# A change to a kernel

A Trainium2 kernel in Tile for eight cores. Each change is traced through the code before it is run; then its result is given, and at the end why.

## The inputs

From the reference program:

~~~python
kernel_name = 'mk_hybrid_d1_jaxref_r4_0144c8'
~~~

The reference program's inputs, by name, type and shape, before any split over the cores:

~~~text
L0_attn_a_x: bfloat16 [8, 1024, 256]
L0_attn_a_W_qkv: bfloat16 [768, 256]
L0_attn_a_b_qkv: bfloat16 [768]
L0_attn_a_W_o: bfloat16 [256, 256]
L0_attn_a_b_o: bfloat16 [256]
L0_attn_b_W_qkv: bfloat16 [256, 768]
L0_attn_b_W_out: bfloat16 [256, 256]
L0_attn_b_b_out: bfloat16 [256]
L0_ffn_w_gate: bfloat16 [704, 256]
L0_ffn_w_up: bfloat16 [704, 256]
L0_ffn_w_down: bfloat16 [256, 704]
~~~

## The kernel

This version passes the check below.

~~~python
import heapq
import numpy as np
import ml_dtypes
import concourse.bass as bass
from concourse import mybir
from contextlib import ExitStack
A = mybir.AluOpType
F = mybir.ActivationFunctionType
D = mybir.dt
AX = mybir.AxisListType
BF = ml_dtypes.bfloat16
NT = 8
NEG = -1e30
LAG = 8
FLAG_AT = 14.0
DEN_LO, DEN_HI = 1e-26, 1e30
FLOOR = 1e-12 * 16384.0
def input_shard_spec():
    return {"L0_attn_a_x": (("core_a", "core_b", "hbm"), None, None)}
def _tables():
    p = np.arange(128)
    parts = {}
    parts["ident"] = np.eye(128)
    g = p % 64 == 0
    ok_prev = (p[:, None] > p[None, :]) | g[:, None] | g[None, :]
    parts["prev"] = np.where(ok_prev, 0.0, NEG)
    parts["qprev"] = parts["prev"].T
    parts["qdiag"] = np.where(p[None, :] <= p[:, None], 0.0, NEG)
    parts["qfar"] = np.where(g[:, None] | g[None, :], 0.0, NEG)
    inv = 1.0 / 10000.0 ** (np.arange(8, dtype=np.float32) / np.float32(8))
    ang = np.arange(1024, dtype=np.float32)[None, :] * inv[(p % 16) // 2][:, None].astype(np.float32)
    parts["cos"] = np.cos(ang.astype(np.float64))
    parts["sin"] = np.sin(ang.astype(np.float64))
    hh = p // 16
    parts["hm"] = np.repeat((hh[:, None] == np.arange(8)[None, :]).astype(float)[:, :, None], 2, axis=2).reshape(128, 16)
    m = np.arange(32)
    parts["selq"] = ((p[None, :] == 64 * (m % 2)[:, None])).astype(float)
    gm = (m // 2)[:, None] == np.arange(16)[None, :]
    parts["gm"] = np.repeat(gm.astype(float)[:, :, None], 17, axis=2).reshape(32, 272)
    for c in range(2):
        parts["hsel%d" % c] = (np.arange(16)[:, None] == (8 * c + (p % 16) // 2)[None, :]).astype(float)
    parts = {k: np.concatenate([a, np.zeros((128 - a.shape[0], a.shape[1]))]) for k, a in parts.items()}
    off, o = {}, 0
    for k, v in parts.items():
        off[k] = (o, v.shape[1])
        o += v.shape[1]
    tab = np.concatenate(list(parts.values()), axis=1).astype(BF)
    f = np.zeros((128, 8), np.float32)
    f[:, 0] = (hh % 2 == 0)
    f[:, 1] = (hh % 2 == 1)
    f[:, 2] = np.where(g, -30000.0, 0.0)
    f[:, 3] = -0.5
    f[:, 4] = 0.5
    return tab, off, f
def kernel(tc, ins, outs):
    nc = tc.nc
    v, g, s, t = nc.vector, nc.gpsimd, nc.scalar, nc.tensor
    bf, f32, f16, u16 = D.bfloat16, D.float32, D.float16, D.uint16
    tabnp, off, fnp = _tables()
    tabd = nc.inline_tensor(tabnp)
    fd = nc.inline_tensor(fnp)
    groups = [list(range(8))]
    with ExitStack() as es:
        cst = es.enter_context(tc.sbuf_pool(name="cst", bufs=1))
        wk = es.enter_context(tc.sbuf_pool(name="wk", bufs=2))
        pp = es.enter_context(tc.sbuf_pool(name="pp", bufs=8))
        psS = es.enter_context(tc.psum_pool(name="psS", bufs=3))
        psO = es.enter_context(tc.psum_pool(name="psO", bufs=1))
        psF = es.enter_context(tc.psum_pool(name="psF", bufs=2))
        psA = es.enter_context(tc.psum_pool(name="psA", bufs=2))
        pid = nc.sync.partition_id()
        tab = cst.tile([128, tabnp.shape[1]], bf, name="tab")
        ftab = cst.tile([128, 8], f32, name="ftab")
        X = cst.tile([128, NT, 256], bf, name="X")
        xv = ins["L0_attn_a_x"][0].rearrange("(i p) d -> p i d", p=128)
        setup = cst.tile([128, 4480], bf, name="setup")
        gqf = setup[:]
        wqkv_a = gqf[:, 0:1536].rearrange("p (a b) -> p a b", b=256)
        wo_a = gqf[:, 1536:2048].rearrange("p (a b) -> p a b", b=256)
        wgu_s = gqf[0:88, 2048:2560].rearrange("p (a b) -> p a b", b=256)
        wdn_s = gqf[0:32, 2560:3264]
        wq = gqf[0:88, 3264:3776].rearrange("p (a b) -> p a b", b=256)
        wd = gqf[0:32, 3776:4480]
        brow = cst.tile([128, 512], bf, name="brow")
        bvc = cst.tile([128, 2], bf, name="bvc")
        boa = cst.tile([1, 256], bf, name="boa")
        bob = cst.tile([128, 256], bf, name="bob")
        ba = cst.tile([128, 256], bf, name="ba")
        e0 = cst.tile([128, 128], bf, name="e0")
        v.memset(brow[:], 0.0)
        v.memset(bob[:], 0.0)
        v.memset(ba[:], 0.0)
        v.memset(e0[:], 0.0)
        v.memset(e0[0:1], 1.0)
        wqkv_b = cst.tile([128, 2, 768], bf, name="wqkv_b")
        wout_b = cst.tile([128, 2, 256], bf, name="wout_b")
        def T(name):
            o, n = off[name]
            return tab[:, o:o + n]
        ident = T("ident")
        nc.sync.dma_start(out=X[:, 0:2], in_=xv[:, 0:2])
        nc.scalar.dma_start(out=tab[:, 0:128], in_=tabd[:, 0:128])
        nc.sync.dma_start(out=wqkv_a[:], in_=ins["L0_attn_a_W_qkv"][:].rearrange("(c p) k -> p c k", p=128))
        nc.scalar.dma_start(out=ftab[:], in_=fd[:, :])
        bq = ins["L0_attn_a_b_qkv"]
        nc.scalar.dma_start(out=brow[0:1], in_=bq[0:512].unsqueeze(0))
        nc.scalar.dma_start(out=wo_a[:], in_=ins["L0_attn_a_W_o"][:].rearrange("(c p) k -> p c k", p=128))
        for k, nm in enumerate(("gate", "up")):
            src = ins["L0_ffn_w_" + nm][:].rearrange("(b j) k -> j b k", j=16)
            for jj in range(2):
                nc.sync.dma_start(out=wgu_s[44 * jj:44 * jj + 44, k, :], in_=src[bass.ds(pid * 2 + jj, 1), :, :])
        src = ins["L0_ffn_w_down"][:].rearrange("(b j) k -> j b k", j=16)
        for jj in range(2):
            nc.sync.dma_start(out=wdn_s[16 * jj:16 * jj + 16, :], in_=src[bass.ds(pid * 2 + jj, 1), :, :])
        nc.scalar.dma_start(out=bvc[:], in_=bq[512:768].rearrange("(c p) -> p c", p=128))
        nc.scalar.dma_start(out=boa[:], in_=ins["L0_attn_a_b_o"][:].unsqueeze(0))
        nc.sync.dma_start(out=X[:, 2:8], in_=xv[:, 2:8])
        wbs = ins["L0_attn_b_W_qkv"][:].rearrange("(b c j) n -> c j b n", c=2, j=8)
        for c in range(2):
            nc.sync.dma_start(out=wqkv_b[:, c], in_=wbs[c])
        nc.sync.dma_start(out=tab[:, 128:], in_=tabd[:, 128:])
        nc.sync.dma_start(out=wout_b[:], in_=ins["L0_attn_b_W_out"][:].rearrange("(c p) k -> p c k", p=128))
        nc.sync.dma_start(out=bob[0:1], in_=ins["L0_attn_b_b_out"][:].unsqueeze(0))
        every = cst.tile([128, NT, 8, 256], bf, name="every")
        WA = cst.tile([128, 8, 544], bf, name="WA")
        wqkvT = cst.tile([128, 2, 768], bf, name="wqkvT")
        woT = cst.tile([128, 2, 256], bf, name="woT")
        def pmA(shape, dt):
            return psA.tile(shape, dt, name="mA", tag="mA")
        pmB = pmA
        def pmF(shape, dt):
            return psF.tile(shape, dt, name="mF", tag="mF")
        def tr_weights(src, nch, dst):
            for c in range(2):
                for b in range(0, nch, 6):
                    n = min(6, nch - b)
                    ps = pmF([128, 1024], bf)
                    for q in range(n):
                        t.transpose(ps[:, 128 * q:128 * q + 128], src[:, b + q, 128 * c:128 * c + 128], ident)
                    nc.any.tensor_copy(dst[:, c, 128 * b:128 * (b + n)], ps[:, :128 * n])
        Va = cst.tile([128, NT, 16, 17], bf, name="Va")
        Vb = cst.tile([128, NT, 16, 17], bf, name="Vb")
        Ka = cst.tile([128, NT, 2, 128], bf, name="Ka")
        QmA = [cst.tile([128, 2, 8, 128], bf, name="QmA%d" % k) for k in range(2)]
        QmB = [cst.tile([128, 2, 8, 128], bf, name="QmB%d" % k) for k in range(2)]
        og = cst.tile([128, 272], bf, name="og")
        QKG = cst.tile([128, 4, NT, 16], bf, name="QKG")
        QKB = cst.tile([128, NT, 4, 128], bf, name="QKB")
        VG = cst.tile([128, 2, 8, 17], bf, name="VG")
        wsw = cst.tile([128, 2, 512], bf, name="wsw")
        def quant(dst, src, nb, P, k6, key, vj, rstd=None):
            am = wk.tile([128, nb], f32, name="am" + key)
            s2 = wk.tile([128, nb], f32, name="s2" + key)
            rs = wk.tile([128, nb], bf, name="rs" + key)
            sb = wk.tile([128, nb], bf, name="sb" + key)
            v16 = wk.tile([128, nb * 16], f16, name="v16" + key)
            v.tensor_reduce(am[:P], src, axis=AX.X, op=A.max, apply_absolute_value=True)
            if rstd is None:
                v.tensor_scalar(s2[:P], am[:P], 16384.0 / 6.0, 1e-12 * 16384.0 / k6, op0=A.mult, op1=A.max)
                g.tensor_scalar(sb[:P], am[:P], k6 * 16384.0 / 6.0, 1e-12 * 16384.0, op0=A.mult, op1=A.max)
            else:
                v.tensor_scalar(s2[:P], am[:P], 16384.0 / 6.0, rstd[1], op0=A.mult, op1=A.max)
                v.tensor_scalar(sb[:P], s2[:P], rstd[0], FLOOR, op0=A.mult, op1=A.mult)
            with nc.allow_low_precision(reason="bf16 block scales"):
                v.reciprocal(rs[:P], s2[:P])
            if vj:
                vv = v16[:P].rearrange("p (j b) -> p j b", b=nb)
                sj, dj = src.rearrange("p b j -> p j b"), dst.rearrange("p b j -> p j b")
                rb, sbb = rs[:P].unsqueeze(1).to_broadcast([P, 16, nb]), sb[:P].unsqueeze(1).to_broadcast([P, 16, nb])
            else:
                vv = v16[:P].rearrange("p (b j) -> p b j", j=16)
                sj, dj = src, dst
                rb, sbb = rs[:P].unsqueeze(2).to_broadcast([P, nb, 16]), sb[:P].unsqueeze(2).to_broadcast([P, nb, 16])
            yield 0.9
            v.tensor_tensor(vv, sj, rb, op=A.mult)
            vb = v16[:P].bitcast(u16)
            v.tensor_scalar(vb, vb, 255.0, None, op0=A.add)
            yield 0.8
            v.tensor_scalar(vb, vb, 0xFE00, None, op0=A.bitwise_and)
            v.tensor_tensor(dj, vv, sbb, op=A.mult)
            yield 0.8
        def run(gen):
            for _ in gen:
                pass
        share = cst.tile([128, 544], bf, name="share")
        def prep_ffn():
            for k in range(2):
                run(quant(wq[:, k].rearrange("p (j b) -> p b j", b=16),
                          wgu_s[:, k].rearrange("p (b j) -> p b j", j=16), 16, 88, 1.0, "x2", False))
            ps = pmF([128, 1024], bf)
            for k in range(2):
                for kc in range(2):
                    q = 2 * k + kc
                    t.transpose(ps[:, 88 * q:88 * q + 88], wq[:, k, 128 * kc:128 * kc + 128], ident[:88, :88])
            nc.any.tensor_copy(share[:, 0:352], ps[:, 0:352])
            run(quant(wd[:].rearrange("p (j b) -> p b j", b=44), wdn_s[:].rearrange("p (b j) -> p b j", j=16), 44, 32, 1.0, "h2", False))
            ps = pmF([128, 1024], bf)
            for kc in range(6):
                P = 128 if kc < 5 else 64
                t.transpose(ps[:P, 32 * kc:32 * kc + 32], wd[:, 128 * kc:128 * kc + P], ident[:32, :32])
            nc.any.tensor_copy(share[:, 352:512], ps[:, 0:160])
            nc.any.tensor_copy(share[0:64, 512:544], ps[0:64, 160:192])
            g.memset(share[64:128, 512:544], 0.0)
        def wgu_rhs(k, c, hf):
            o = 176 * k + 88 * c
            return WA[:, 4 * hf:4 * hf + 4, o:o + 88]
        def wdn_rhs(kc, P, natural):
            w = WA[:P, :, 352 + 32 * kc:352 + 32 * kc + 32]
            if natural:
                return w.rearrange("p r (two b) -> p b r two", b=16)
            return w
        def perm(ap):
            return ap.rearrange("p (b j) -> p j b", j=16)
        def ln_stats(x, key):
            st = wk.tile([128, 6], f32, name="st" + key)
            mv = wk.tile([128, 2], f32, name="mv" + key)
            rr = wk.tile([128, 2], f32, name="rr" + key)
            v.bn_stats(st[:], x)
            v.bn_aggr(mv[:], st[:])
            n = 2 if key[0] == "f" else 1
            v.tensor_scalar(mv[:, 1:2], mv[:, 1:2], 1e-5, None, op0=A.add)
            g.tensor_tensor(rr[:, 0:n], mv[:, 1:2].to_broadcast([128, n]), ftab[:, 3:3 + n], op=A.pow)
            return mv, rr
        def transpose2(src, key, pm):
            ps = pm([128, 1024], bf)
            for c in range(2):
                t.transpose(ps[:, 128 * c:128 * c + 128], src[:, 128 * c:128 * c + 128], ident)
            xT = wk.tile([128, 2, 128], bf, name="xT" + key)
            nc.any.tensor_copy(xT[:].rearrange("p a b -> p (a b)"), ps[:, 0:256])
            return xT
        pend = []
        def pop():
            pend.pop(0)()
        def attn_block(j, Qm, Kt, Vt, O, mask, first, last):
            for r in range(4):
                c, hh = r // 2, 4 * (r % 2)
                S = psS.tile([128, 4, 128], f32, name="S")
                if mask == "prev":
                    t.matmul(S[:], ident, T("prev").unsqueeze(1).to_broadcast([128, 4, 128]), start=True, stop=False)
                t.matmul(S[:], Kt(j, c), Qm[:, c, hh:hh + 4, :], start=(mask != "prev"), stop=not safe[0])
                if safe[0]:
                    t.matmul(S[:], e0[:], Mrow[:, 512 * r:512 * r + 512].rearrange("p (a b) -> p a b", b=128), start=False, stop=True)
                P = pp.tile([128, 4, 128], bf, name="P")
                s.activation(P[:].rearrange("p a b -> p (a b)"), S[:].rearrange("p a b -> p (a b)"), F.Exp, scale=0.25)
                if mask == "diag":
                    g.affine_select(out=P[:], in_=P[:], pattern=[[0, 4], [1, 128]], base=0, channel_multiplier=-1,
                                    compare_op=A.is_ge, fill=0.0)
                def mm2(P=P, r=r):
                    for q in range(4):
                        h = 4 * r + q
                        t.matmul(O[:, h, :], P[:, q, :], Vt[:, j, h, :], start=(first and h == 0), stop=last, skip_group_check=True)
                yield 0.5
                pend.append(mm2)
                while len(pend) > 4:
                    pop()
        def diag_q(Qm, Q, both=False):
            for h in range(8):
                (nc.scalar if both and h % 2 else nc.sync).dma_start(out=Qm[16 * h:16 * h + 16, :, h, :], in_=Q[16 * h:16 * h + 16])
        RC = cst.tile([128, 2 * NT, 16], f32, name="RC")
        safe = [False]
        Mrow = gqf[:, 0:2048]
        def max_pass(Qm, tiles):
            nch = (len(tiles) + 3) // 4
            mx = wk.tile([128, 16, 2], f32, name="mx")
            if nch == 1:
                v.memset(mx[:, :, 1], NEG)
            for h in range(16):
                for ch in range(nch):
                    part = tiles[4 * ch:4 * ch + 4]
                    n = len(part)
                    S = psS.tile([128, 4, 128], f32, name="S")
                    for k, (kt, mask) in enumerate(part):
                        if mask is not None:
                            t.matmul(S[:, k, :], ident, T(mask), start=True, stop=False)
                        t.matmul(S[:, k, :], Qm[:, h // 8, h % 8, :], kt(h // 8), start=(mask is None), stop=True)
                    v.tensor_reduce(mx[:, h, ch:ch + 1], S[:, 0:n, :].rearrange("p a b -> p (a b)"), axis=AX.X, op=A.max)
            m1 = wk.tile([128, 16], f32, name="mxm")
            v.tensor_tensor(m1[:], mx[:, :, 0], mx[:, :, 1], op=A.max)
            nm = wk.tile([128, 16], bf, name="nm")
            v.tensor_scalar(nm[:], m1[:], -1.0, None, op0=A.mult)
            ps = pmA([128, 1024], bf)
            t.transpose(ps[0:16, 0:128], nm[:], ident)
            MT = wk.tile([16, 128], bf, name="MT")
            v.tensor_copy(MT[:], ps[0:16, 0:128])
            for h in range(16):
                nc.sync.dma_start(out=Mrow[0:1, 128 * h:128 * h + 128], in_=MT[h:h + 1, :])
            return MT
        def norm(O, key, idx):
            rc = RC[:, idx, :]
            v.reciprocal(rc, O[:, :, 16])
            on = wk.tile([128, 16, 16], bf, name="on" + key, bufs=8)
            v.tensor_tensor(on[:], O[:, :, 0:16], rc.unsqueeze(2).to_broadcast([128, 16, 16]), op=A.mult)
            return on
        def finish_attn(on, wT, bias, xres, dst, key, pm):
            yield 0.8
            oT = transpose2(on[:].rearrange("p a b -> p (a b)"), "o" + key, pm)
            yield 0.8
            ps = pm([128, 512], f32)
            o = ps[:, 0:256]
            t.matmul(o, e0[:], perm(bias[:]), start=True, stop=False)
            t.matmul(o, ident, xres, start=False, stop=False)
            for c in range(2):
                t.matmul(o, oT[:, c], perm(wT[:, c, :]), start=False, stop=(c == 1))
            nc.any.tensor_copy(dst[:], o)
            yield 0.8
        lastxn = [None]
        def A_prep(i):
            xn = wk.tile([128, 256], bf, name="xna")
            mv, rr = ln_stats(X[:, i, :], "a")
            lastxn[0] = v.tensor_scalar(xn[:], X[:, i, :], mv[:, 0:1], rr[:, 0:1], op0=A.subtract, op1=A.mult)
            xT = transpose2(xn[:], "a", pmA)
            Q = wk.tile([128, 2, 128], bf, name="Qa")
            ps = pmA([128, 512], f32)
            for m in range(4):
                o = ps[:, 128 * m:128 * m + 128]
                if m < 2:
                    t.matmul(o, brow[:, 128 * m:128 * m + 128], e0[:], start=True, stop=False)
                for c in range(2):
                    t.matmul(o, wqkvT[:, c, 128 * m:128 * m + 128], xT[:, c], start=(m >= 2 and c == 0), stop=(c == 1))
            nc.any.tensor_copy(Q[:].rearrange("p a b -> p (a b)"), ps[:, 0:256])
            diag_q(QmA[i % 2], Q, i == 0)
            Q2 = QmA[i % 2]
            nc.any.tensor_copy(Ka[:, i].rearrange("p a b -> p (a b)"), ps[:, 256:512])
            ps = pmA([128, 512], f32)
            for c in range(2):
                t.matmul(ps[:, 0:256], xT[:, c], wqkvT[:, c, 512:768], start=(c == 0), stop=(c == 1))
            nc.any.tensor_copy(Va[:, i, :, 0:16], ps[:, 0:256].rearrange("p (h d) -> p h d", d=16))
            Q2a[i] = Q2
        Q2a = {}
        def A_job(i, done):
            if safe[0]:
                max_pass(Q2a[i], [((lambda c, j=j: Ka[:, j, c, :]), "qdiag" if j == i else None) for j in range(i + 1)])
            O = psO.tile([128, 16, 17], f32, name="O")
            for k, j in enumerate([i] + list(range(i))):
                yield from attn_block(j, Q2a[i], lambda j, c: Ka[:, j, c, :], Va, O, "diag" if j == i else None, k == 0, k == i)
                if k == 0 and i + 1 < NT:
                    A_prep(i + 1)
            pend.append(lambda: done(norm(O, "a", i)))
        def F_stage(x1, dst, last, key, act_u):
            mv, rr = ln_stats(x1[:], "f" + key)
            xc = wk.tile([128, 256], bf, name="xc" + key)
            v.tensor_scalar(xc[:], x1[:], mv[:, 0:1], 1.0 / FLOOR, op0=A.subtract, op1=A.mult)
            yield 1.2
            xq = wk.tile([128, 256], bf, name="xq" + key)
            yield from quant(xq[:].rearrange("p (j b) -> p b j", b=16), xc[:].rearrange("p (j b) -> p b j", b=16), 16, 128,
                             1.0, "x" + key, True, rstd=(rr[:, 0:1], rr[:, 1:2]))
            xT = transpose2(xq[:], "f" + key, pmF)
            yield 0.8
            h = wk.tile([128, 704], bf, name="h" + key)
            for hf in range(2):
                pg = pmF([128, 512], f32)
                pu = pmF([128, 512], f32)
                for k, ps in ((0, pg), (1, pu)):
                    for c in range(2):
                        t.matmul(ps[:, 0:352], xT[:, c], wgu_rhs(k, c, hf), start=(c == 0), stop=(c == 1))
                th = wk.tile([128, 352], bf, name="th" + key)
                s.activation(th[:], pg[:, 0:352], F.Tanh, scale=0.5)
                if act_u:
                    a = wk.tile([128, 352], bf, name="ab")
                    u = wk.tile([128, 352], bf, name="u")
                    s.activation(u[:], pu[:, 0:352], F.Copy)
                    v.scalar_tensor_tensor(a[:], th[:], 1.0, pg[:, 0:352], op0=A.add, op1=A.mult)
                    v.tensor_tensor(h[:, 352 * hf:352 * hf + 352], a[:], u[:], op=A.mult)
                else:
                    a = wk.tile([128, 352], f32, name="aa")
                    v.scalar_tensor_tensor(a[:], th[:], 1.0, pg[:, 0:352], op0=A.add, op1=A.mult)
                    v.tensor_tensor(h[:, 352 * hf:352 * hf + 352], a[:], pu[:, 0:352], op=A.mult)
                yield 1.8
            hq = wk.tile([128, 768], bf, name="hq" + key)
            g.memset(hq[:, 704:768], 0.0)
            yield from quant(hq[:, 0:704].rearrange("p (j b) -> p b j", b=44), h[:].rearrange("p (j b) -> p b j", b=44), 44, 128, 0.5, "h" + key, True)
            ps = pmF([128, 1024], bf)
            for kc in range(6):
                t.transpose(ps[:, 128 * kc:128 * kc + 128], hq[:, 128 * kc:128 * kc + 128], ident)
            hT = wk.tile([128, 6, 128], bf, name="hT" + key)
            nc.any.tensor_copy(hT[:].rearrange("p a b -> p (a b)"), ps[:, 0:768])
            yield 1.2
            ps = pmF([128, 512], f32)
            o = ps[:, 0:256]
            t.matmul(o, ident, x1[:].rearrange("p (j b) -> p b j", b=16) if last else x1[:], start=True, stop=False)
            for kc in range(6):
                t.matmul(o, hT[:, kc], wdn_rhs(kc, 128, last), start=False, stop=(kc == 5))
            nc.any.tensor_copy(dst[:], o)
            yield 1.4
        def B_prep(i, x2):
            xn = wk.tile([128, 256], bf, name="xnb")
            mv, rr = ln_stats(x2[:], "b")
            v.tensor_scalar(xn[:], x2[:], mv[:, 0:1], rr[:, 0:1], op0=A.subtract, op1=A.mult)
            yield 1.8
            xT = transpose2(xn[:], "b", pmB)
            yield 0.8
            m1 = wk.tile([128, 4, 128], bf, name="m1")
            m2 = wk.tile([128, 4, 128], bf, name="m2")
            for w, md, tb in ((wqkv_b, m1, "cos"), (wsw, m2, "sin")):
                ps = pmB([128, 512], f32)
                for m in range(4):
                    for c in range(2):
                        t.matmul(ps[:, 128 * m:128 * m + 128], w[:, c, 128 * m:128 * m + 128], xT[:, c], start=(c == 0), stop=(c == 1))
                v.tensor_tensor(md[:], ps[:].rearrange("p (a b) -> p a b", b=128),
                                T(tb)[:, 128 * i:128 * i + 128].unsqueeze(1).to_broadcast([128, 4, 128]), op=A.mult)
                yield 0.8
            QK = QKB[:, i]
            v.tensor_tensor(QK, m1[:], m2[:], op=A.add)
            gl = QK.rearrange("p m (a b) -> p m a b", b=64)[:, :, :, 0]
            hm = T("hm").rearrange("p (h two) -> p h two", two=2)
            for m in range(4):
                g.tensor_tensor(QKG[:, m, i, :].rearrange("p (h two) -> p h two", two=2),
                                gl[:, m].unsqueeze(1).to_broadcast([128, 8, 2]), hm, op=A.mult)
            ps = pmB([128, 512], f32)
            for c in range(2):
                t.matmul(ps[:, 0:256], xT[:, c], wqkv_b[:, c, 512:768], start=(c == 0), stop=(c == 1))
            nc.any.tensor_copy(Vb[:, i, :, 0:16], ps[:, 0:256].rearrange("p (h d) -> p h d", d=16))
            while i >= 2 and i - 2 not in bdone:
                yield 0.5
            Q2 = QmB[i % 2]
            diag_q(Q2, QK[:, 0:2], i >= 5)
            Q2b[i] = Q2
            yield 1.5
        Q2b = {}
        def B_job(i, done):
            O = psO.tile([128, 16, 17], f32, name="O")
            if i >= 2:
                tt = i - 2
                for h in range(8):
                    nc.sync.dma_start(out=VG[16 * tt + 2 * h:16 * tt + 2 * h + 2, :, h, :],
                                      in_=Vb[0:128:64, tt].rearrange("p (c h) d -> p c h d", c=2)[:, :, h, :])
            if safe[0]:
                MT = max_pass(Q2b[i], [((lambda c, j=j: QKB[:, j, 2 + c, :]), "qdiag" if j == i else "qprev" if j == i - 1 else "qfar")
                                       for j in range(i + 1)])
            Q = QKB[:, i, 0:2]
            kb = lambda j, c: QKB[:, j, 2 + c, :]
            if i >= 1:
                yield from attn_block(i - 1, Q2b[i], kb, Vb, O, "prev", True, False)
            yield from attn_block(i, Q2b[i], kb, Vb, O, "diag", i == 0, i < 2)
            if i >= 2:
                n = i - 1
                ps = pmB([128, 512], f32)
                for c in range(2):
                    t.matmul(ps[:, 128 * c:128 * c + 128], QKG[:, 2 + c].rearrange("p a b -> p (a b)"), Q[:, c], start=True, stop=not safe[0])
                    if safe[0]:
                        t.matmul(ps[:, 128 * c:128 * c + 128], T("hsel%d" % c)[0:16], MT[:], start=False, stop=True)
                Pg = wk.tile([128, 2, 128], bf, name="Pg")
                s.activation(Pg[:].rearrange("p a b -> p (a b)"), ps[:, 0:256], F.Exp, scale=0.25)
                yield 0.5
                ps = pmB([128, 512], f32)
                for j in range(n):
                    for c in range(2):
                        o = ps[:, 32 * j + 16 * c:32 * j + 16 * c + 16]
                        t.matmul(o, QKB[:, j, 2 + c], QKG[:, c, i, :], start=True, stop=not safe[0])
                        if safe[0]:
                            t.matmul(o, e0[:], Mrow.rearrange("p (h a b) -> p h a b", h=16, a=2)[:, 8 * c:8 * c + 8, :, 0], start=False, stop=True)
                Pq = wk.tile([128, 6, 32], bf, name="Pq")
                s.activation(Pq[:, 0:n].rearrange("p a b -> p (a b)"), ps[:, 0:32 * n], F.Exp, scale=0.25, bias=ftab[:, 2:3])
                yield 0.5
                while pend:
                    pop()
                for c in range(2):
                    rows = slice(0, 16 * n if safe[0] else 128)
                    t.matmul(O[:, 8 * c:8 * c + 8, :].rearrange("p a b -> p (a b)"), Pg[rows, c],
                             VG[rows, c].rearrange("p a b -> p (a b)"), start=False, stop=False, skip_group_check=True)
                ps = pmB([128, 512], f32)
                for j in range(n):
                    t.matmul(ps[0:32, 0:272], Pq[:, j], Vb[:, j].rearrange("p a b -> p (a b)"), start=(j == 0), stop=(j == n - 1))
                v.tensor_tensor(og[0:32], ps[0:32, 0:272], T("gm")[0:32], op=A.mult)
                def last():
                    t.matmul(O[:].rearrange("p a b -> p (a b)"), T("selq"), og[:], start=False, stop=True, skip_group_check=True)
                    done(norm(O, "b", NT + i))
                pend.append(last)
            else:
                pend.append(lambda: done(norm(O, "b", NT + i)))
        g.memset(Va[:, :, :, 16:17], 1.0)
        for q in QmA:
            v.memset(q[:].rearrange("p a b c -> p (a b c)").bitcast(f32), 0.0)
        tr_weights(wqkv_a, 6, wqkvT)
        tr_weights(wo_a, 2, woT)
        ps = pmF([128, 512], f32)
        for c in range(2):
            t.matmul(ps[0:1, 0:256], bvc[:, c:c + 1], woT[:, c, :], start=(c == 0), stop=(c == 1))
        v.tensor_tensor(ba[0:1], ps[0:1, 0:256], boa[:], op=A.add)
        def setup_b():
            nc.any.memset(Vb[:, :, :, 16:17], 1.0)
            nc.any.memset(QKG[:], 0.0)
            nc.any.memset(og[:], 0.0)
            nc.any.memset(VG[:], 0.0)
            for q in QmB:
                nc.any.memset(q[:].rearrange("p a b c -> p (a b c)").bitcast(f32), 0.0)
            for c in range(2):
                we = wqkv_b[:, c, 0:512].rearrange("p (a two) -> p a two", two=2)
                se = wsw[:, c].rearrange("p (a two) -> p a two", two=2)
                s.activation(se[:, :, 0], we[:, :, 1], F.Copy, scale=-1.0)
                s.activation(se[:, :, 1], we[:, :, 0], F.Copy)
        ready = set()
        bdone = {}
        def run_all(cc):
            ready.clear()
            bdone.clear()
            A_prep(0)
            heap = []
            seq = [0]
            def spawn(at, gen):
                heapq.heappush(heap, (at, seq[0], gen))
                seq[0] += 1
            now = [0.0]
            def ffn_weights():
                yield 0.0
                with tc.issue_after(lastxn[0].ins):
                    prep_ffn()
                cc.remote_dma_broadcast_einops(WA[:], share[:], remote_sem=cc.sems[NT], repeat="R p f -> S p R f")
                cc.wait_inc(cc.sems[NT], 16, acquire=[WA[:]])
                yield 4.0
                setup_b()
            def b_done(i, on):
                bdone[i] = on
                if i == NT - 1 and not safe[0]:
                    spawn(now[0], check_denominators(cc))
            def attn_lane():
                a, b = 0, 0
                while a < NT or b < NT:
                    if a < NT and not (b in ready and a - b >= LAG):
                        i = a
                        a += 1
                        yield from A_job(i, lambda on, i=i: spawn(now[0] + 0.5, chain(i, on)))
                    elif b in ready:
                        i = b
                        b += 1
                        yield from B_job(i, lambda on, i=i: b_done(i, on))
                    else:
                        while pend:
                            pop()
                        yield 0.5
                while pend:
                    pop()
            def chain(i, on):
                x1 = wk.tile([128, 256], bf, name="x1", bufs=6)
                yield from finish_attn(on, woT, ba, perm(X[:, i, :]), x1, "a", pmA)
                x2 = wk.tile([128, 256], bf, name="x2", bufs=8)
                yield from F_stage(x1, x2, False, "1", True)
                yield from B_prep(i, x2)
                ready.add(i)
                while i not in bdone:
                    yield 0.5
                x3 = wk.tile([128, 256], bf, name="x3", bufs=8)
                yield from finish_attn(bdone[i], wout_b, bob, x2[:], x3, "b", pmB)
                x4 = wk.tile([128, 256], bf, name="x4", bufs=8)
                yield from F_stage(x3, x4, True, "2", True)
                cc.remote_dma_broadcast_einops(every[:, i], x4[:], remote_sem=cc.sems[i], repeat="R p f -> S p R f")
                cc.wait_inc(cc.sems[i], 16, acquire=[every[:, i]])
                nc.sync.dma_start(out=outs[0][:, 128 * i:128 * i + 128, :].rearrange("r p f -> p r f"), in_=every[:, i])
            spawn(0.0, attn_lane())
            if not safe[0]:
                spawn(2.2, ffn_weights())
            while heap:
                now[0], _, gen = heapq.heappop(heap)
                try:
                    dt = next(gen)
                except StopIteration:
                    continue
                spawn(now[0] + dt, gen)
        bad = cst.tile([128, 16], bf, name="bad")
        FG = cst.tile([128, 8, 16], bf, name="FG")
        flag = cst.tile([1, 1], D.int32, name="flag")
        onec = cst.tile([128, 1], bf, name="onec")
        def check_denominators(cc):
            rc = RC[:].rearrange("p a b -> p (a b)")
            ck = wk.tile([128, 256], f32, name="ck")
            v.tensor_scalar(ck[:], rc, 1.0 / DEN_HI, None, op0=A.is_ge)
            v.scalar_tensor_tensor(ck[:], rc, 1.0 / DEN_LO, ck[:], op0=A.is_le, op1=A.mult)
            gd = wk.tile([128, 1], f32, name="gd")
            v.tensor_reduce(gd[:], ck[:], axis=AX.X, op=A.min)
            v.tensor_scalar(bad[:], gd[:].to_broadcast([128, 16]), -1.0, 1.0, op0=A.mult, op1=A.add)
            cc.remote_dma_broadcast_einops(FG[:], bad[:], remote_sem=cc.sems[NT + 1], repeat="R p f -> S p R f")
            nc.any.memset(onec[:], 1.0)
            yield FLAG_AT
            cc.wait_inc(cc.sems[NT + 1], 16, acquire=[FG[:]])
            ps = pmA([128, 512], f32)
            t.matmul(ps[0:1, 0:128], onec[:], FG[:].rearrange("p a b -> p (a b)"), start=True, stop=True)
            fm = wk.tile([1, 1], f32, name="fm")
            v.tensor_reduce(fm[:], ps[0:1, 0:128], axis=AX.X, op=A.max)
            v.tensor_scalar(flag[:], fm[:], 0.5, None, op0=A.is_gt)
        with tc.collective(replica_groups=groups, shared_outs=[every[:], WA[:], FG[:]], sems=NT + 2) as cc:
            run_all(cc)
        redo = nc.values_load(flag[0:1, 0:1], min_val=0, max_val=1)
        with tc.If(redo != 0):
            safe[0] = True
            v.memset(Mrow, 0.0)
            v.memset(VG[:], 0.0)
            v.memset(QKG[:], 0.0)
            with tc.collective(replica_groups=groups, shared_outs=[every[:]], sems=NT) as cc:
                run_all(cc)
~~~

## The check

Each version is built for the chip and then run in the instruction-level simulator with its race detector on. The run must end, and the outputs must be finite and agree with the reference within bounds. A version can fail by a data race, a semaphore race, a deadlock, NaN or inf, wrong values, a read of memory that it has not written, or a refusal by the build. The simulator fills memory that was never written with NaN and refuses most reads of bytes that still belong to an earlier tile. Tile gives a tile its slot at its first write; tiles of one tag take their slots in the order in which the code first writes them, while other ready work may be reordered; a deadlock over slots is found when the kernel is built.

## Change 1, to the kernel above

~~~diff
--- before.py
+++ after.py
@@ -148,13 +148,20 @@
         QKB = cst.tile([128, NT, 4, 128], bf, name="QKB")
         VG = cst.tile([128, 2, 8, 17], bf, name="VG")
         wsw = cst.tile([128, 2, 512], bf, name="wsw")
-        def quant(dst, src, nb, P, k6, key, vj, rstd=None):
+        def quant(dst, src, nb, P, k6, key, vj, rstd=None, off=""):
             am = wk.tile([128, nb], f32, name="am" + key)
             s2 = wk.tile([128, nb], f32, name="s2" + key)
             rs = wk.tile([128, nb], bf, name="rs" + key)
             sb = wk.tile([128, nb], bf, name="sb" + key)
             v16 = wk.tile([128, nb * 16], f16, name="v16" + key)
-            v.tensor_reduce(am[:P], src, axis=AX.X, op=A.max, apply_absolute_value=True)
+            if "m" in off and nb == 44:
+                half = wk.tile([128, 352], bf, name="half" + key)
+                flat = src.rearrange("p b j -> p j b")
+                g.tensor_tensor(half[:].rearrange("p (j b) -> p j b", b=nb), flat[:, 0:8], flat[:, 8:16], op=A.abs_max)
+                yield 0.9
+                v.tensor_reduce(am[:P], half[:].rearrange("p (j b) -> p b j", b=nb), axis=AX.X, op=A.max)
+            else:
+                v.tensor_reduce(am[:P], src, axis=AX.X, op=A.max, apply_absolute_value=True)
             if rstd is None:
                 v.tensor_scalar(s2[:P], am[:P], 16384.0 / 6.0, 1e-12 * 16384.0 / k6, op0=A.mult, op1=A.max)
                 g.tensor_scalar(sb[:P], am[:P], k6 * 16384.0 / 6.0, 1e-12 * 16384.0, op0=A.mult, op1=A.max)
@@ -174,11 +181,15 @@
             yield 0.9
             v.tensor_tensor(vv, sj, rb, op=A.mult)
             vb = v16[:P].bitcast(u16)
-            v.tensor_scalar(vb, vb, 255.0, None, op0=A.add)
+            if "a" in off:
+                g.tensor_scalar(vb, vb, 255.0, 1.0, op0=A.add, op1=A.mult)
+                yield 0.6
+            else:
+                v.tensor_scalar(vb, vb, 255.0, None, op0=A.add)
             yield 0.8
             v.tensor_scalar(vb, vb, 0xFE00, None, op0=A.bitwise_and)
-            v.tensor_tensor(dj, vv, sbb, op=A.mult)
-            yield 0.8
+            (g if "d" in off else v).tensor_tensor(dj, vv, sbb, op=A.mult)
+            yield 1.8 if "d" in off else 0.8
         def run(gen):
             for _ in gen:
                 pass
@@ -336,14 +347,14 @@
                 if k == 0 and i + 1 < NT:
                     A_prep(i + 1)
             pend.append(lambda: done(norm(O, "a", i)))
-        def F_stage(x1, dst, last, key, act_u):
+        def F_stage(x1, dst, last, key, act_u, off=""):
             mv, rr = ln_stats(x1[:], "f" + key)
             xc = wk.tile([128, 256], bf, name="xc" + key)
             v.tensor_scalar(xc[:], x1[:], mv[:, 0:1], 1.0 / FLOOR, op0=A.subtract, op1=A.mult)
             yield 1.2
             xq = wk.tile([128, 256], bf, name="xq" + key)
             yield from quant(xq[:].rearrange("p (j b) -> p b j", b=16), xc[:].rearrange("p (j b) -> p b j", b=16), 16, 128,
-                             1.0, "x" + key, True, rstd=(rr[:, 0:1], rr[:, 1:2]))
+                             1.0, "x" + key, True, rstd=(rr[:, 0:1], rr[:, 1:2]), off=off)
             xT = transpose2(xq[:], "f" + key, pmF)
             yield 0.8
             h = wk.tile([128, 704], bf, name="h" + key)
@@ -368,7 +379,7 @@
                 yield 1.8
             hq = wk.tile([128, 768], bf, name="hq" + key)
             g.memset(hq[:, 704:768], 0.0)
-            yield from quant(hq[:, 0:704].rearrange("p (j b) -> p b j", b=44), h[:].rearrange("p (j b) -> p b j", b=44), 44, 128, 0.5, "h" + key, True)
+            yield from quant(hq[:, 0:704].rearrange("p (j b) -> p b j", b=44), h[:].rearrange("p (j b) -> p b j", b=44), 44, 128, 0.5, "h" + key, True, off=off)
             ps = pmF([128, 1024], bf)
             for kc in range(6):
                 t.transpose(ps[:, 128 * kc:128 * kc + 128], hq[:, 128 * kc:128 * kc + 128], ident)
@@ -534,7 +545,7 @@
                 x1 = wk.tile([128, 256], bf, name="x1", bufs=6)
                 yield from finish_attn(on, woT, ba, perm(X[:, i, :]), x1, "a", pmA)
                 x2 = wk.tile([128, 256], bf, name="x2", bufs=8)
-                yield from F_stage(x1, x2, False, "1", True)
+                yield from F_stage(x1, x2, False, "1", True, "")
                 yield from B_prep(i, x2)
                 ready.add(i)
                 while i not in bdone:
@@ -542,7 +553,7 @@
                 x3 = wk.tile([128, 256], bf, name="x3", bufs=8)
                 yield from finish_attn(bdone[i], wout_b, bob, x2[:], x3, "b", pmB)
                 x4 = wk.tile([128, 256], bf, name="x4", bufs=8)
-                yield from F_stage(x3, x4, True, "2", True)
+                yield from F_stage(x3, x4, True, "2", True, "mad" if i <= 4 else "")
                 cc.remote_dma_broadcast_einops(every[:, i], x4[:], remote_sem=cc.sems[i], repeat="R p f -> S p R f")
                 cc.wait_inc(cc.sems[i], 16, acquire=[every[:, i]])
                 nc.sync.dma_start(out=outs[0][:, 128 * i:128 * i + 128, :].rearrange("r p f -> p r f"), in_=every[:, i])
~~~

### Trace

1. Hunks in order.
 - `quant` gains `off=""`. With "m" and `nb == 44` it adds a wk tile `half`+key ([128, 352] bf16, 2 slots), a Pool `abs_max`, one yield and a reduce from `half`.
 - With "a" the u16 add of 255 moves to Pool with `op1=A.mult` by 1.0, plus a yield of 0.6.
 - With "d" the last multiply moves to Pool and the last yield grows from 0.8 to 1.8.
 - `F_stage` gains `off` and hands it to both `quant` calls.
 - Stage 1 passes "". Stage 2 passes "mad" for `i <= 4`, else "".
 - PSUM tags and semaphores are not changed in any hunk.

2. Does the new name `off` break the table lookup? `kernel` already has `tabnp, off, fnp = _tables()`, and `T` reads `off[name]`. The parameters shadow it only inside `quant` and `F_stage`. `T` is a closure over the kernel's dictionary, and neither body indexes `off`; `ident` is already an access pattern. In `quant` the test `"m" in off` meets a string in every call: `prep_ffn` uses the default, `F_stage` passes "" or "mad". `yield 1.8 if "d" in off else 0.8` parses as one conditional value.

3. Shapes of the "m" path, key `h2`, nb = 44, P = 128. `src` is `h[:].rearrange("p (j b) -> p b j", b=44)`, so [128, 44, 16]; `flat` is [128, 16, 44], the contiguous order of `h`. `flat[:, 0:8]` and `flat[:, 8:16]` are each [128, 8, 44], 352 elements, and `half` seen as (j b) is [128, 8, 44]. All of `half` is written. The reduce reads it as [128, 44, 8] over j and gives [128, 44], the shape of `am[:P]`. No byte of `half` is read unwritten. `h` itself is filled by both trips of `hf`, columns 0:352 and 352:704, before `quant` begins.

4. Is the value the same? The old line takes max |x| over 16 values. The new pair takes max(|x_j|, |x_{j+8}|) for j = 0..7, then the maximum of eight non-negative numbers. `h` is bf16 and `half` is bf16, so an absolute value or a selection rounds nothing. `am` remains fp32. The result is identical if `abs_max` means the maximum of magnitudes, as its name says.

5. Legality of `abs_max` on Pool. Operands are `h` and `half`, both SBUF, so the PSUM ban on GpSimd is not touched. Whether Pool accepts this ALU operation in a tensor_tensor, the Trainium skill does not say. It stays a residual build risk; the code elsewhere has only `pow`, `mult` and `max` on `g`.

6. The "a" path. `vb = v16[:P].bitcast(u16)`; `g.tensor_scalar(vb, vb, 255.0, 1.0, op0=A.add, op1=A.mult)`. Could Pool's arithmetic change the bits? The Trainium skill's GPSIMD engine reference says the ordinary elementwise path computes in fp32. The largest fp16 pattern here comes from x / (am·16384/6), magnitude about 6/16384, bits far below 0x7C00; with the sign bit, well under 0xC000. Adding 255 stays below 65536 and below 2^24, so it is exact, and multiplying by 1.0 changes nothing. The `bitwise_and` with 0xFE00 remains on `v`. In-place operation names identical elements for input and output, on each core's own partitions.

7. The "d" path: `dj = vv * sbb`, fp16 by bf16 into bf16. `xq` and `hq[:, 0:704]` are SBUF, `sbb` is a step-0 broadcast [128, 16, nb]. `QKG` products on `g` also take a broadcast input. The single multiply rounds once to bf16 as before.

8. Is anything unordered between Vector and Pool? For one tile the chain is `v` multiply into `v16`, `g` add, `v` and, `g` multiply, then PE transposes of `xq` or `hq`. Each is an access of a Tile tile through that tile or its bitcast, so Tile emits the semaphores. Pool neighbours: `g.memset(hq[:, 704:768])` touches other columns than 0:704, and every Pool read is on the partition that wrote it. The warning about consecutive Pool instructions concerns partitions of another Q7 core; nothing here crosses cores. Shared-port blocking costs time only.

9. Do the longer yields let chains overtake each other and cross slot orders? Extra per slow chain: x quant 0.6 + 1.0 = 1.6; h quant 0.9 + 0.6 + 1.0 = 2.5; together 4.1. Stage 2 lasts 13.2 fast, 17.3 slow.
 - A jobs take 2(i+1) each, so all end at 72, since `LAG` is 8. B0 ends at 74, B1 at 78, and later ones take 5.0 (eight blocks at 0.5, plus two yields of 0.5).
 - Job i's `last` is popped at the fourth append of job i+1, at s+2.0. So `bdone[3]` ≈ 90, `bdone[4]` ≈ 95, `bdone[5]` ≈ 100, `bdone[6]` ≈ 105, `bdone[7]` ≈ 108.
 - Early popping by the idle branch would shorten a gap. B6 becomes ready 1.5 to 2.0 after `bdone[4]`, by s5+4.0, before B5 ends at s5+5.0. The idle branch is not taken there.

10. The critical pair is slow 4 and fast 5. Chain 4 begins stage 2 near 97.4, writes `hq` near 107.1, finishes the h quant near 112.1 and the stage near 114.7. Chain 5 begins near 102.4, `hq` near 110.5, h quant to 113.0, end near 115.6. Polling shifts either by less than 0.5. The gap of 5.0 less at most 0.5 exceeds 4.1, so all tags keep the order 4, 5.

11. Two slots each: is a third tile ever needed while two are open? `hq` spans: chain 3 102.1–107.1, chain 4 107.1–112.1, chain 5 110.5–113.0, chain 6 from 115.5, chain 7 from 118.5. At most two are open. `half` has spans of 0.9, one chain at a time. `v16h2`, `rs`, `sb` open inside the `hq` span. x-quant spans are 4.1 at most, at spacing 5. `mF` tiles open and close between yields, so no PSUM slot is held over the new yields. No cycle over slots appears. The redo build repeats the same order, since `max_pass` adds no yields.

12. Space. Growth is 352·2·2 = 1408 bytes per partition. The cst tiles sum to about 116.2 kB, wk and pp to about 88.3 kB: about 204.5 kB before, 205.9 kB after, against about 212,800. About 7 kB remain, less padding of small tiles; the pools should fit.

13. Broadcast of `x4`, `cc.wait_inc(cc.sems[i], 16, ...)` and the output DMA are unaltered; each i has its own semaphore and every core builds the same order. Later Pool work does not change an increment.

14. Weighing: no certain fault was found. The riskiest new access is the Pool rewriting of `v16` through `vb` between two Vector instructions; `vb = v16[:P].bitcast(u16)` keeps it on the tracked tile and closes it. What remains is the acceptance of `abs_max` by Pool (a refusal, met first at build) and, smaller, the slot order of chains 4 and 5. The forecast is a pass.

Verdict before the run: it passes the check (chance of passing: 82 in 100).

### Result

The version was refused by the build.

~~~text
AssertionError: tensor_tensor on nc.gpsimd: abs_max with in0 dt.bfloat16, in1 dt.bfloat16 and out dt.bfloat16 has no Pool-engine datapath: with a floating-point out the Pool engine runs only pow, or add, subtract and mult on floating-point inputs (neuron-cc: NCC_IBIR766 "the Pool engine only supports pow/add/subtract/mult for float TensorTensor", or NCC_IXCG966 / NCC_IXCG083 when in0 is a 32- or 64-bit integer); use nc.vector.tensor_tensor
~~~

## Trying a fix

Step 5 named this risk. The message refuses the Pool `tensor_tensor` with `abs_max`, bf16 for in0, in1 and out: `h` halves into `half`. Pool runs only pow, add, subtract and mult there. The fold needs Vector, which the message names; the Pool add and multiply of change 1 may stay.

~~~diff
--- before.py
+++ after.py
@@ -158,5 +158,5 @@
                 half = wk.tile([128, 352], bf, name="half" + key)
                 flat = src.rearrange("p b j -> p j b")
-                g.tensor_tensor(half[:].rearrange("p (j b) -> p j b", b=nb), flat[:, 0:8], flat[:, 8:16], op=A.abs_max)
+                v.tensor_tensor(half[:].rearrange("p (j b) -> p j b", b=nb), flat[:, 0:8], flat[:, 8:16], op=A.abs_max)
                 yield 0.9
                 v.tensor_reduce(am[:P], half[:].rearrange("p (j b) -> p b j", b=nb), axis=AX.X, op=A.max)
~~~

The fold keeps its operands, shapes and yield and only moves to Vector, so values, space (1408 bytes more per partition) and yield order are unchanged. The Pool multiply into `dj` has floating-point operands and an allowed operation. The refusal came before other checks: the u16 `g.tensor_scalar` with add and mult could be refused next, and the slot order of chains 4 and 5 is not yet confirmed. Both weigh less than the mended line. Chance of passing: 82 in 100.

The patched version stopped with an error in the simulator.

~~~text
concourse.bass_interp.WorkerFailure: Worker process crashed during simulation: 1 (exit code 1), 2 (exit code 1), 3 (exit code 1), 4 (exit code 1), 5 (exit code 1), 6 (exit code 1), 7 (exit code 1), 8 (exit code 1)
Worker 1 raised NotImplementedError: DVE TensorTensor wait:S[DVE_88]>=392 out=[dt.bfloat16@halfh2_3436_set:[[352, 128], [1, 352]]] in=[dt.bfloat16@h2_3251_set:[[704, 128], [1, 352]], dt.bfloat16@h2_3251_set+352:[[704, 128], [1, 352]]] op=AluOpType.abs_max  update:S[DVE_88]++1 layer=timed_kernel: abs_max has no VectorE implementation on trn2 (neuron-cc rejects it); use GpSimd
(The other workers' errors are in this exception's `raised`, and on stderr.)
~~~

### A second try, on top of the first

The first try met the Pool refusal, and the build then went through, but its patch fell short: it assumed that Vector runs what Pool would not. The simulator now names that very instruction, a DVE TensorTensor from `h2_3251_set`, offsets 0 and 352, into `halfh2_3436_set`, 352 elements each, and says that `abs_max` has no VectorE implementation on trn2. Its advice to use GpSimd meets the first refusal, since all three operands are bf16. So neither engine takes this fold as a `tensor_tensor` with `abs_max`, and it is the only `abs_max` printed. A repair that keeps the fold has to form max(|a|, |b|) from operations other than `abs_max`. On Vector max(-a, a) is |a|; taking the maximum with -b and then with b gives the folded value. That keeps `half`, its reduce and both Pool moves.

~~~diff
--- before.py
+++ after.py
@@ -158,5 +158,8 @@
                 half = wk.tile([128, 352], bf, name="half" + key)
                 flat = src.rearrange("p b j -> p j b")
-                v.tensor_tensor(half[:].rearrange("p (j b) -> p j b", b=nb), flat[:, 0:8], flat[:, 8:16], op=A.abs_max)
+                hv = half[:].rearrange("p (j b) -> p j b", b=nb)
+                v.scalar_tensor_tensor(hv, flat[:, 0:8], -1.0, flat[:, 0:8], op0=A.mult, op1=A.max)
+                v.scalar_tensor_tensor(hv, flat[:, 8:16], -1.0, hv, op0=A.mult, op1=A.max)
+                v.tensor_tensor(hv, hv, flat[:, 8:16], op=A.max)
                 yield 0.9
                 v.tensor_reduce(am[:P], half[:].rearrange("p (j b) -> p b j", b=nb), axis=AX.X, op=A.max)
~~~

Negation and selection round nothing in bf16, so `half` holds the same magnitudes. The in-place steps name identical elements, and no tile, byte or yield is added. The build already accepted the Pool u16 add and the slot order. Two more Vector instructions per slow chain may shift the schedule, and the first simulator stop left the Pool add and multiply unproven in values. Those two are the remaining risk, and a moderate one. Chance of passing: 85 in 100.

The patched version passed the check.

The run confirms the whole patched change 1 in the check: values, space, slot order, and the Pool add and multiply, though no run tested either alone; it was not run on a chip. The patch cures the fault: `half` is now built from operations that the check accepts. Given up is the Pool placement of the fold: three Vector instructions replace one Pool instruction. No other printed line uses `abs_max`.

## Why change 1 failed

The rule comes from the two messages together. A floating-point `tensor_tensor` on Pool is limited to pow, add, subtract and mult, and on trn2 Vector does not implement `abs_max` in that instruction either. A floating-point `tensor_tensor` with `abs_max` therefore cannot make the fold on either of these engines; the patch that passed builds it on Vector from `mult` and `max`.

Before the change, every maximum of magnitudes was a `v.tensor_reduce` with `apply_absolute_value=True`, which needs no `abs_max`. The other calls never leave that form: the x quant has `nb` 16, and `off` is empty in stage 1, in `prep_ffn` and in stage 2 for `i` above 4.

On a chip. The build refuses this version, so no program exists and nothing reaches a chip.

The trace in hindsight. Step 5 stood on the right line but went wrong in leaving "whether Pool accepts this ALU operation in a tensor_tensor" as a residual risk; step 14 then forecast a pass over it. The assumption was that Pool would take the operation, with no line or message that showed it. The first try made the same assumption for Vector.

The step's own evidence was also blurred: "`pow`, `mult` and `max` on `g`" mixes two instructions. In the kernel before the change `max` on `g` is `op1` of a `tensor_scalar`, and the step's "only" also leaves out `A.is_ge`, the `compare_op` of `g.affine_select`. The `g.tensor_tensor` calls there use only `A.pow` in `ln_stats` and `A.mult` for `QKG`, so nothing printed showed a max-type `tensor_tensor` on Pool.

Step 9's "eight blocks at 0.5" should read two blocks of four yields; its 5.0 stands. Step 10's slot order was a second worry, not a fault: the patched version keeps all the added yields, the 0.9 of "m" included, and passes.

To carry over. When a change moves an elementwise operation to another engine, check that exact ALU operation with that engine, instruction kind and dtypes: a floating-point `tensor_tensor` on GpSimd is limited to pow, add, subtract and mult, a `max` accepted in `tensor_scalar` says nothing about it, and a refusal on one engine does not show that the other has the operation.
